# A change to a kernel

A Trainium2 kernel in raw Bass. Each change is traced through the code before it is run; then its result is given, and at the end why.

## The inputs

The reference program's inputs, by name, type and shape:

~~~text
x: float32 [8, 256, 128]
ctx_1024: float32 [8, 1601, 128]
mask_BxS2_bf0: bool [8, 1601]
g_xattn: float32 [1]
g_ffn: float32 [1]
L0_xattn_Wq: float32 [128, 1024]
L0_xattn_bq: float32 [1024]
L0_xattn_Wk: float32 [128, 1024]
L0_xattn_bk: float32 [1024]
L0_xattn_Wv: float32 [128, 1024]
L0_xattn_bv: float32 [1024]
L0_xattn_Wo: float32 [1024, 128]
L0_xattn_bo: float32 [128]
L0_ffn_W1: float32 [8, 128, 512]
L0_ffn_b1: float32 [8, 512]
L0_ffn_W2: float32 [8, 512, 128]
L0_ffn_b2: float32 [8, 128]
L0_ffn_Wr: float32 [128, 8]
L0_ffn_br: float32 [8]
~~~

## The kernel

This version passes the check below. Parts that the changes do not touch are left out, as marked.

~~~python
import concourse.bass as bass
from concourse import mybir
from contextlib import ExitStack
fp32 = mybir.dt.float32
bf16 = mybir.dt.bfloat16
i32 = mybir.dt.int32
u8 = mybir.dt.uint8
ALU = mybir.AluOpType
ACT = mybir.ActivationFunctionType
AX = mybir.AxisListType
P = 128
B, S, D = 8, 256, 128
SK = 1601
H, DK = 16, 64
E, F = 8, 512
QT = S // P
NT = B * QT
PAIRS = H // 2
FC = F // P
W3 = 3 * P
AHEAD = 3
SUMS = 2
SLOTS = 8
TSLOTS = 4
SCALE = DK ** -0.5
MASKED = -1e30 / SCALE
FLOOR = 5e29
EPS = 1e-5
RS_MAGIC = float(0x5F3759DF)
TAIL = SK - (SK // P) * P
FULL = SK // P
CAP = B * S + (QT + 1) * P
PADS = 2 * QT + 1
PADROW = E * CAP
ROW = 2 * D + 1
MT = (B * S + E * (P - 1)) // P
RING = 8
EARLY = ((B - 1) * S - E * (P - 1) + P - 1) // P
TURNS = (MT - EARLY) // RING
NTILES = MT + 1
assert (MT - EARLY) % RING == 0 and NTILES % RING == 0
NOBODY = 1 << 20
class Count:
    def __init__(self, engine, sem):
        self.engine, self.sem, self.base, self.n = engine, sem, 0, 0
    def up(self, instruction):
        instruction.then_inc(self.sem, 1)
        self.n += 1
    def wait(self):
        self.engine.wait_ge(self.sem, self.base + self.n)
    def enter(self, turn, each):
        self.fixed, self.base, self.n, self.each = self.base + self.n, self.base + self.n + turn * each, 0, each
    def leave(self, turns):
        assert self.n == self.each, (self.n, self.each)
        self.base, self.n = self.fixed + turns * self.each, 0
def settle(engine):
    engine.nop(nofuse=True)
def wait(engine, sem, value):
    if not isinstance(value, int) or value > 0:
        engine.wait_ge(sem, value)
def flamingo_layer(nc, x, ctx_in, mask, g_attn, g_ffn, wq, bq, wk, bk, wv, bv, wo, bo, w1, b1, w2, b2, wr, br, out):
    ctx = ExitStack()
    with ctx:
        def sb(name, shape, dt=fp32):
            return ctx.enter_context(nc.sbuf_tensor(name, shape, dt))
        def pb(name):
            return ctx.enter_context(nc.psum_tensor(name, [P, 512], fp32))
        def sem(name):
            return ctx.enter_context(nc.semaphore(name))
        sorted_rows = nc.dram_tensor("sorted_rows", (PADROW + P, ROW), fp32, kind="Internal").ap()
# ... lines 71 to 99 left out
        W2R = RING
        w_in = sb("w_in", [P, W2R * FC * D])
        wq_s, wk_s, wv_s = (w_in[:, i * H * DK:(i + 1) * H * DK] for i in range(3))
        wo_s = sb("wo_s", [P, PAIRS, D])
        B1_AT, W2_AT = F, F + FC
        PACK = W2_AT + FC * D
        packs = sb("packs", [P, E, PACK])
        w1_s = packs[:, :, 0:F]
        w2_s = packs[:, :, W2_AT:PACK].rearrange("p e (c d) -> p e c d", c=FC)
        wr_s = sb("wr_s", [P, E])
        NB = 3 * PAIRS + E * FC
        bias_rows = sb("bias_rows", [NB, P])
        bias_T = sb("bias_T", [P, NB])
        relu_b1 = sb("relu_b1", [P, E, FC])
        relu_col = sb("relu_col", [P, E, FC, E])
        others_p = sb("others_p", [P, E])
        ones_f = sb("ones_f", [P, E])
        eye = sb("eye", [P, E, E])
        br_all = sb("br_all", [P, E])
# ... lines 119 to 123 left out
        before = sb("before", [P, P], bf16)
# ... lines 125 to 166 left out
        count_1 = sb("count_1", [1, E])
        full_c = sb("full_c", [1, E, B * QT])
        tiles_e = sb("tiles_e", [1, E])
        tiles_to = sb("tiles_to", [1, E])
        jump = sb("jump", [1, E])
        passed = sb("passed", [1, NTILES, E])
        jumped = sb("jumped", [1, NTILES, E])
        tab_f = sb("tab_f", [1, 2, NTILES])
        tile_expert = sb("tile_expert", [1, NTILES], i32)
        tile_row = sb("tile_row", [1, NTILES], i32)
        pad_at = sb("pad_at", [1, E], i32)
        b2_s = sb("b2_s", [E, D])
        empty = sb("empty", [E, D])
        rest = sb("rest", [E, D])
        sel = sb("sel", [E, E, P])
        rest_all = sb("rest_all", [P, E, D])
        tile_in = sb("tile_in", [P, RING, ROW])
        tile_out = sb("tile_out", [P, RING, D])
        tile_T = sb("tile_T", [P, 2, P])
        w1_now = nat[:, :].rearrange("p (r n) -> p r n", r=W1R)
        w2_now = w_in[:, :].rearrange("p (r n) -> p r n", r=W2R)
        hidden = sb("hidden", [P, 2, F])
        ps_s = [pb("ps_s0"), pb("ps_s1")]
        ps_t = [pb("ps_t0"), pb("ps_t1")]
        ps_o = pb("ps_o")
        ps_q = pb("ps_q")
        ps_kv = pb("ps_kv")
        ps_w = pb("ps_w")
        ps_lg = ps_w[:, 0:QT * E].rearrange("p (t e) -> p t e", e=E)
        ps_rk = ps_w[:, 0:QT * E].rearrange("p (t e) -> p t e", e=E)
        ps_ct = ps_w[:, QT * E:QT * E + E]
        ps_wvo, ps_blind = ps_w[:, 0:D], ps_w[:, S:S + QT * B]
        ps_mean, ps_y = ps_w[:, 0:P], ps_w[:, P:P + D]
        kv_banks, q_banks = [ps_t[0], ps_t[1], ps_o], [ps_q, ps_kv, ps_w]
        ps_x = ps_s
        ps_h = ps_t
        ps_out = [ps_o, ps_kv]
        ps_c = ps_kv[0:E, 0:D]
        ps_rest = ps_kv[0:E, D:2 * D]
        ps_all = [ps_kv, ps_w]
        ld_x = [sem(f"ld_x{b}") for b in range(2)]
        ld_c = [sem(f"ld_c{b}") for b in range(2)]
        ld_wq, ld_wk, ld_wv = ([sem(f"ld_w{n}{half}") for half in range(2)] for n in "qkv")
        ld_wo, ld_mask0, ld_x1 = sem("ld_wo"), sem("ld_mask0"), sem("ld_x_second")
        ld_bias, ld_small, ld_mask, ld_ffn = sem("ld_bias"), sem("ld_small"), sem("ld_mask"), sem("ld_ffn")
        ld_ctx = sem("ld_ctx")
        ident_ready, const_ready = sem("ident_ready"), sem("const_ready")
        tails_zero = sem("tails_zero")
        pool_chain, dve_chain = sem("pool_chain"), sem("dve_chain")
        biasT_done, biasT_ready = sem("biasT_done"), sem("biasT_ready")
# ... lines 217 to 240 left out
        b1_ready, col_ready = sem("b1_ready"), sem("col_ready")
        empty_done, empty_kept, rest_done, rest_ready = (sem("empty_done"), sem("empty_kept"), sem("rest_done"),
                                                         sem("rest_ready"))
        rest_spread, rest_kept = sem("rest_spread"), sem("rest_kept")
# ... lines 245 to 255 left out
        def _(sp):
# ... lines 257 to 286 left out
            for e in range(E):
                sp.dma_start(w2_s[:, e], w2[e].rearrange("(c p) d -> p c d", p=P)).then_inc(ld_ffn, 16)
            sp.dma_start(b2_s[:, :], b2).then_inc(ld_ffn, 16)
            with sp.Fori(1, B) as b:
                sp.wait_ge(ctx_sum_ready, b)
                sp.dma_start(ctx_buf[:, 0:FULL], ctx_in[bass.ds(b, 1), 0:FULL * P, :].rearrange(
                    "o (p j) d -> p (o j) d", p=P)).then_inc(ld_ctx, 16)
                sp.dma_start(ctx_buf[0:TAIL, FULL:FULL + 1], ctx_in[bass.ds(b, 1), FULL * P:SK, :].rearrange(
                    "o p d -> p o d")).then_inc(ld_ctx, 16)
            sp.wait_ge(const_ready, CONSTS)
            sp.dma_start(sorted_rows[PADROW:PADROW + P, :], pad_rows[:, 0, :]).then_inc(padded, 16)
            sp.wait_ge(pad_ready, 1)
# ... lines 299 to 321 left out
        @block.gpsimd
        def _(pool):
            g = nc.gpsimd
            n = Count(pool, pool_chain)
            n.up(g.memset(ident[:, :], 0.0))
            n.wait()
            g.affine_select(out=ident[:, :], in_=ident[:, :], compare_op=ALU.not_equal, fill=1.0, base=0,
                            pattern=[[-1, P]], channel_multiplier=1).then_inc(ident_ready, 1)
            n.up(g.memset(causal[:, :], 0.0))
            n.up(g.memset(ones_b[:, :], 1.0))
            n.up(g.memset(ones_f[:, :], 1.0))
            n.up(g.memset(eye[:, :, :], 0.0))
            n.wait()
            for c0 in (0, 2 * P):
                g.affine_select(out=causal[:, c0:c0 + P], in_=causal[:, c0:c0 + P], compare_op=ALU.is_ge,
                                fill=MASKED, base=0, pattern=[[-1, P]], channel_multiplier=1
                                ).then_inc(const_ready, 1)
            g.affine_select(out=before[:, :], in_=ones_b[:, :], compare_op=ALU.is_gt, fill=0.0, base=0,
                            pattern=[[1, P]], channel_multiplier=-1).then_inc(const_ready, 1)
            g.memset(mean_w[:, :], 1.0 / SK).then_inc(const_ready, 1)
            g.memset(ones_r[:, :], 1.0).then_inc(const_ready, 1)
            g.memset(relu_b1[:, :, :], 0.0).then_inc(const_ready, 1)
            n.up(g.iota(iota_i[:, :], pattern=[[1, 64]], base=0, channel_multiplier=0))
            g.iota(token_ids[:, :], pattern=[[P, NT]], base=0, channel_multiplier=1).then_inc(const_ready, 1)
            g.memset(early_e[:, :], 0.0).then_inc(const_ready, 1)
            n.wait()
            g.tensor_scalar(e_less[:, :], iota_i[:, 0:E], -1000.0, None, ALU.add).then_inc(const_ready, 1)
            g.tensor_scalar(region[:, :], iota_i[:, 0:E], float(CAP), None, ALU.mult).then_inc(const_ready, 1)
            g.tensor_scalar(next_row[:, :], iota_i[:, 0:E], float(CAP), None, ALU.mult).then_inc(const_ready, 1)
            g.tensor_scalar(tile_f[:, :], iota_i[0:1, 0:NTILES], 1.0, None, ALU.mult).then_inc(const_ready, 1)
            g.tensor_scalar(steps_f[:, :], iota_i[0:1, 0:B * QT], float(P), None, ALU.mult
                            ).then_inc(const_ready, 1)
            g.affine_select(out=eye[:, :, :], in_=eye[:, :, :], compare_op=ALU.not_equal, fill=1.0, base=0,
                            pattern=[[1, E], [-1, E]], channel_multiplier=0).then_inc(const_ready, 1)
            g.affine_select(out=others_p[:, :], in_=ones_f[:, 0:E], compare_op=ALU.not_equal, fill=0.0, base=0,
                            pattern=[[-1, E]], channel_multiplier=1).then_inc(const_ready, 1)
            g.memset(ctx_buf[:, FULL, :], 0.0).then_inc(tails_zero, 1)
            pool.wait_ge(xnorm_ready, QT)
            n.up(g.memset(sel[:, :, :], 0.0))
            n.up(g.memset(pad_rows[:, :, :], 0.0))
            n.wait()
            g.affine_select(out=sel[:, :, :], in_=sel[:, :, :], compare_op=ALU.not_equal,
                            fill=1.0, base=0, pattern=[[-1, E], [0, P]], channel_multiplier=1
                            ).then_inc(const_ready, 1)
            g.memset(pad_rows[:, :, 2 * D:ROW].bitcast(i32), NOBODY).then_inc(const_ready, 1)
            def normalise(p, h, slot):
                if h == 0:
                    pool.wait_ge(inv_ready, p + 1)
                    settle(pool)
                for t, (lo, hi) in enumerate(((0, P), (P, W3))):
                    g.tensor_scalar(prob[:, slot, lo:hi], prob[:, slot, lo:hi], row_inv[:, slot, t:t + 1], 1.0,
                                    ALU.mult, ALU.mult).then_inc(prob_ready, 1)
            def sum_context(b):
                pool.wait_ge(ld_ctx, 32 * b + 32)
                g.tensor_tensor(ctx_buf[:, 0:6, :], ctx_buf[:, 0:6, :], ctx_buf[:, 6:12, :], ALU.add
                                ).then_inc(half_summed, 1)
                pool.wait_ge(half_summed, b + 1)
                g.tensor_tensor(ctx_buf[:, 9:12, :], ctx_buf[:, 0:3, :], ctx_buf[:, 3:6, :], ALU.add
                                ).then_inc(csum_ready, 1)
# ... lines 381 to 393 left out
            def scatter(b):
                pool.wait_ge(slots_ready, b + 1)
                settle(pool)
                for t in range(QT):
                    g.indirect_dma_start(out=sorted_rows[:, :],
                                         out_offset=bass.IndirectOffsetOnAxis(ap=slot_i[:, t:t + 1], axis=0),
                                         in_=rows[:, t, :], in_offset=None).then_inc(scattered, 16)
            def batch(b, first=False, last=False):
                for j in range(PAIRS):
                    if not (last and j >= PAIRS - SUMS):
                        for h in range(2):
                            normalise(8 * b + j + SUMS, h, (2 * (j + SUMS) + h) % SLOTS)
                    if j == (7 if first else 2 if last else 6):
# ... lines 407 to 409 left out
                        residual_of(b)
                    if j == 4 and not last:
                        sum_context(b + 1)
                    if j == (5 if last else 7) and not first:
                        if last:
                            pool.wait_ge(padded, 16 * (E + 1))
                        scatter(b - 1)
                    if first and j == 0:
                        sum_context(0)
            for j in range(SUMS):
# ... lines 420 to 428 left out
            def store(tile, r):
                pool.wait_ge(out_ready, tile + 1)
                settle(pool)
                g.indirect_dma_start(
                    out=out_rows, out_offset=bass.IndirectOffsetOnAxis(
                        ap=tile_in[:, r, 2 * D:ROW].bitcast(i32), axis=0),
                    in_=tile_out[:, r, :], in_offset=None, bounds_check=B * S - 1, oob_is_err=False
                ).then_inc(out_stored[r], 16)
# ... lines 437 to 447 left out
        def _(act):
            s = nc.scalar
            def context_now(b):
                act.wait_ge(ld_c[1], 16 * (B - 1))
                wait(act, inT_done, b)
                s.activation(ctx_now[:, :, :], ctx_nat[:, bass.ds(b * QT, QT), :], ACT.Copy
                             ).then_inc(ctxnow_ready, 1)
            def keep_inT(b):
                act.wait_ge(inT_done, b + 1)
                s.activation(in_T[:, :], ps_q[:, :], ACT.Copy).then_inc(inT_ready, 1)
            def keep_q(p, j, bank=ps_q):
                act.wait_ge(q_done, p + 1)
                s.activation(q_T[:, j, :], bank[:, 0:S], ACT.Identity,
                             bias=bias_T[:, j:j + 1]).then_inc(q_act, 1)
            def keep_kv(p, j, bank=ps_kv):
                act.wait_ge(kv_done, p - 1)
                s.activation(k_T[:, j, :], bank[:, 0:S], ACT.Identity,
                             bias=bias_T[:, PAIRS + j:PAIRS + j + 1]).then_inc(k_kept, 1)
                s.activation(v_nat[:, :, j * P:(j + 1) * P],
                             bank[:, S:2 * S].rearrange("p (t n) -> p t n", t=QT), ACT.Copy).then_inc(v_kept, 1)
            def keep_oT(b, p, j):
                act.wait_ge(pv_done, p + 1)
                wait(act, wo_done, b)
                s.activation(o_T[:, j, :], ps_o[:, 0:S], ACT.Identity,
                             bias=bias_T[:, 2 * PAIRS + j:2 * PAIRS + j + 1]).then_inc(oT_kept, 1)
            def exponential(p, h, slot):
                head = 2 * p + h
                act.wait_ge(max_ready, 2 * head + 2)
                wait(act, probT_done, head + 1 - SLOTS)
                for t, (lo, hi) in enumerate(((0, P), (P, W3))):
                    s.activation(prob[:, slot, lo:hi], masked[:, slot % 2, lo:hi], ACT.Exp,
                                 bias=neg_max[:, slot, t:t + 1], scale=-1.0,
                                 accum_out=row_sum[:, slot, t:t + 1]).then_inc(exp_done, 1)
            def keep_wvT(half):
                act.wait_ge(wvT_done, half + 1)
                s.activation(wv_T[:, half * (PAIRS // 2):(half + 1) * (PAIRS // 2), :],
                             ps_w[:, :].rearrange("p (c n) -> p c n", n=P), ACT.Copy).then_inc(wvT_kept, 1)
            def keep_wvo():
                act.wait_ge(wvo_done, 1)
                s.activation(wvo[:, :], ps_wvo, ACT.Copy).then_inc(wvo_kept, 1)
                s.activation(blind_col[:, :, :], ps_blind.rearrange("p (t b) -> p b t", t=QT), ACT.Copy
                             ).then_inc(blind_kept, 1)
            def keep_mean(b):
                act.wait_ge(mean_done, b + 1)
                s.activation(ctx_mean[:, :], ps_mean, ACT.Copy).then_inc(mean_kept, 1)
            def keep_y(b):
                act.wait_ge(y_done, b + 1)
                wait(act, residual_ready, b)
                s.activation(tg_mean[:, :], ps_y, ACT.Identity, scale=tg[:, 0:1]).then_inc(y_kept, 1)
            def keep_x2T(b):
                act.wait_ge(x2T_done, b + 1)
                s.activation(x2_T[:, :], ps_w[:, S:2 * S], ACT.Copy).then_inc(x2T_kept, 1)
# ... lines 500 to 538 left out
            def expert_of(tile):
                return act.value_load(tile_expert[0:1, tile:tile + 1], min_val=0, max_val=E - 1)
            def early_w1(tile):
                expert = expert_of(tile)
                act.wait_ge(residual_ready, B)
                s.activation(w1_now[:, tile, :], packs[:, bass.ds(expert, 1), 0:W2_AT], ACT.Copy
                             ).then_inc(w1_early, 1)
            def keep_rest(half):
                act.wait_ge(rest_spread, half + 1)
                s.activation(rest_all[:, half * (E // 2):(half + 1) * (E // 2), :],
                             ps_all[half][:, :].rearrange("p (e d) -> p e d", d=D), ACT.Copy).then_inc(rest_kept, 1)
            for i, b_ in enumerate((bq, bk, bv)):
                act.dma_start(bias_rows[i * PAIRS:(i + 1) * PAIRS, :],
# ... lines 552 to 558 left out
            def first_k(j):
                act.wait_ge(k01_done, j + 1)
                s.activation(k_T[:, j, :], kv_banks[j][:, 0:S], ACT.Identity,
                             bias=bias_T[:, PAIRS + j:PAIRS + j + 1]).then_inc(k_kept, 1)
            def first_v(j):
                act.wait_ge(v01_done, 1)
                s.activation(v_nat[:, :, j * P:(j + 1) * P],
                             ps_o[:, j * S:(j + 1) * S].rearrange("p (t n) -> p t n", t=QT), ACT.Copy
                             ).then_inc(v_kept, 1)
            def last_q(j):
                act.wait_ge(q_done, j + 1)
                s.activation(q_T[:, j, :], q_banks[j % 3][:, 0:S], ACT.Identity, bias=bias_T[:, j:j + 1]
                             ).then_inc(q_last, 1)
            def exponentials(p):
                for h in range(2):
                    exponential(p, h, 2 * p + h)
# ... lines 575 to 595 left out
            def keep_tileT(tile, r):
                act.wait_ge(tileT_done, tile + 1)
                s.activation(tile_T[:, r % 2, :], ps_x[r % 2][:, 0:P], ACT.Copy).then_inc(tileT_kept, 1)
            def keep_hidden(tile, r):
                act.wait_ge(h_done, tile + 1)
                for c in range(FC):
                    s.activation(hidden[:, r % 2, c * P:(c + 1) * P], ps_h[r % 2][:, c * P:(c + 1) * P], ACT.Relu,
                                 bias=w1_now[:, r % W1R, B1_AT + c:B1_AT + c + 1]).then_inc(h_kept, 1)
# ... lines 604 to 620 left out
        def _(dve):
            v = nc.vector
            n = Count(dve, dve_chain)
            def inverse_root_step(step, a, y, t, final):
                n.wait()
                if step == 0:
                    n.up(v.tensor_scalar(y.bitcast(i32), a.bitcast(i32), -0.5, RS_MAGIC, ALU.mult, ALU.add))
                elif step % 3 == 1:
                    n.up(v.tensor_tensor(t, y, y, ALU.mult))
                elif step % 3 == 2:
                    n.up(v.scalar_tensor_tensor(out=t, in0=t, scalar=-0.5, in1=a, op0=ALU.mult, op1=ALU.mult))
                else:
                    n.up(v.scalar_tensor_tensor(out=final if step == 9 else y, in0=t, scalar=1.5, in1=y,
                                                op0=ALU.add, op1=ALU.mult))
            def norm_stats(b):
                for t in range(b * QT, (b + 1) * QT):
                    n.up(v.bn_stats(stats[:, t, :], x_nat[:, t, :]))
            def norm_sums(b):
                n.wait()
                for t in range(b * QT, (b + 1) * QT):
                    n.up(v.bn_aggr(mv[:, t, :], stats[:, t, :]))
            def norm_scales(lo, hi, step):
                if step == 0:
                    n.wait()
                    n.up(v.tensor_scalar(rs_a[:, lo:hi], mv[:, lo:hi, 1], EPS, None, ALU.add))
                elif step < 11:
                    inverse_root_step(step - 1, rs_a[:, lo:hi], rs_y[:, lo:hi], rs_t[:, lo:hi], rstd[:, lo:hi])
                else:
                    n.wait()
                    n.up(v.scalar_tensor_tensor(out=nmr[:, lo:hi], in0=mv[:, lo:hi, 0], scalar=-1.0,
                                                in1=rstd[:, lo:hi], op0=ALU.mult, op1=ALU.mult))
            def normalise_x(b):
                wait(dve, inT_done, b)
                for t in range(QT):
                    i = b * QT + t
                    v.tensor_scalar(x_norm[:, t, :], x_nat[:, bass.ds(i, 1), :], rstd[:, bass.ds(i, 1)],
                                    nmr[:, bass.ds(i, 1)], ALU.mult, ALU.add).then_inc(xnorm_ready, 1)
            def mask_of(b):
                for lo, hi, keys in ((0, P, P), (P, W3, S)):
                    n.up(v.scalar_tensor_tensor(out=mask_now[:, lo:hi], in0=mask_all[:, bass.ds(b, 1), 0:keys],
                                                scalar=MASKED, in1=causal[:, lo:hi], op0=ALU.mult, op1=ALU.add))
                n.wait()
            def maximum(p, h, slot):
                head = 2 * p + h
                dve.wait_ge(scores_done, p + 1)
                wait(dve, exp_done, 2 * (head - 1))
                settle(dve)
                for t, (lo, hi) in enumerate(((0, P), (P, W3))):
                    v.tensor_tensor_reduce(out=masked[:, slot % 2, lo:hi], in0=ps_s[slot % 2][:, lo:hi],
                                           in1=mask_now[:, lo:hi], scale=-SCALE, scalar=FLOOR, op0=ALU.add,
                                           op1=ALU.min, accum_out=neg_max[:, slot, t:t + 1]).then_inc(max_ready, 1)
            def fix_sums(p, slot):
                dve.wait_ge(exp_done, 4 * p + 4)
                n.up(v.tensor_scalar(row_fix[:, slot:slot + 2, :], row_sum[:, slot:slot + 2, :], 1e-30, None,
                                     ALU.max))
            def invert_sums(p, slot):
                wait(dve, prob_ready, 4 * (p + 1) - 2 * SLOTS)
                n.wait()
                v.reciprocal(row_inv[:, slot:slot + 2, :], row_fix[:, slot:slot + 2, :]).then_inc(inv_ready, 1)
            def keep_probT(p, h, slot):
                head = 2 * p + h
                dve.wait_ge(probT_done, head + 1)
                wait(dve, pv_done, p - 1)
                v.tensor_copy(prob_T[:, slot % TSLOTS, :], ps_t[slot % 2][:, 0:W3]).then_inc(probT_kept, 1)
# ... lines 685 to 756 left out
            def sum_context(b):
                dve.wait_ge(csum_ready, b + 1)
                wait(dve, mean_done, b)
                v.reduce_sum(ctx_sum[:, :], ctx_buf[:, 9:13, :].rearrange("p j d -> p d j"), AX.X
                             ).then_inc(ctx_sum_ready, 1)
            def bias_columns(step):
                b1_T = bias_T[:, 3 * PAIRS:NB].rearrange("p (e c) -> p e c", e=E)
                if step == 0:
                    n.up(v.tensor_scalar(relu_b1[:, :, :], b1_T, 0.0, None, ALU.max))
                    v.tensor_copy(packs[:, :, B1_AT:W2_AT], b1_T).then_inc(b1_ready, 1)
                else:
                    n.wait()
                    v.tensor_tensor(relu_col[:, :, :, :], relu_b1[:, :, :, None].to_broadcast([P, E, FC, E]),
                                    eye[:, :, None, :].to_broadcast([P, E, FC, E]), ALU.mult).then_inc(col_ready, 1)
            def tiles_so_far(extra):
                n.up(v.scalar_tensor_tensor(out=count_1[:, :], in0=next_row[0:1, :], scalar=float(extra),
                                            in1=region[0:1, :], op0=ALU.add, op1=ALU.subtract))
                n.wait()
                n.up(v.tensor_tensor(full_c[:, :, :], count_1[:, :, None].to_broadcast([1, E, B * QT]),
                                     steps_f[:, None, :].to_broadcast([1, E, B * QT]), ALU.is_gt))
                n.wait()
                n.up(v.reduce_sum(tiles_e[:, :], full_c[:, :, :], AX.X))
            def passed_by(k0, k1):
                K = k1 - k0
                n.up(v.tensor_tensor(passed[:, 0:K, :], tile_f[:, 0:K, None].to_broadcast([1, K, E]),
                                     tiles_to[:, None, :].to_broadcast([1, K, E]), ALU.is_ge))
            def jumps_of(k0, k1):
                K = k1 - k0
                n.up(v.reduce_sum(tab_f[:, 0, k0:k1], passed[:, 0:K, :], AX.X))
                n.up(v.tensor_tensor(jumped[:, 0:K, :], passed[:, 0:K, :], jump[:, None, :].to_broadcast([1, K, E]),
                                     ALU.mult))
            def expert_and_jump(k0, k1):
                n.up(v.reduce_sum(tab_f[:, 1, k0:k1], jumped[:, 0:k1 - k0, :], AX.X))
                n.up(v.tensor_scalar(tile_expert[:, k0:k1], tab_f[:, 0, k0:k1], float(E - 1), None, ALU.min))
            def first_rows(k0, k1):
                n.up(v.scalar_tensor_tensor(out=tab_f[:, 1, k0:k1], in0=tile_f[:, 0:k1 - k0], scalar=float(P),
                                            in1=tab_f[:, 1, k0:k1], op0=ALU.mult, op1=ALU.add))
            def early_table(step):
                n.wait()
                if step == 0:
                    tiles_so_far(1 - P)
                elif step == 1:
                    n.up(v.tensor_tensor_scan(tiles_to[:, :], ones_r[0:1, 0:E], tiles_e[:, :], 0.0, ALU.mult, ALU.add))
                    n.up(v.tensor_scalar(jump[:, :], tiles_e[:, :], -float(P), float(CAP), ALU.mult, ALU.add))
                elif step == 2:
                    passed_by(0, EARLY)
                    n.up(v.tensor_tensor(before_e[:, :], tiles_e[:, :], tiles_to[:, :], ALU.subtract))
                elif step == 3:
                    jumps_of(0, EARLY)
                    n.up(v.tensor_scalar(before_e[:, :], before_e[:, :], float(EARLY), None, ALU.add))
                elif step == 4:
                    expert_and_jump(0, EARLY)
                    n.up(v.scalar_tensor_tensor(out=early_e[:, 0:E], in0=before_e[:, :], scalar=0.0,
                                                in1=tiles_e[:, :], op0=ALU.max, op1=ALU.min))
                elif step == 5:
                    first_rows(0, EARLY)
                    n.up(v.tensor_tensor(jump_late[:, :], early_e[:, 1:E + 1], early_e[:, 0:E], ALU.subtract))
                    n.up(v.tensor_scalar(start_late[:, :], early_e[:, 0:1], float(P), None, ALU.mult))
                elif step == 6:
                    n.up(v.tensor_scalar(tile_row[:, 0:EARLY], tab_f[:, 1, 0:EARLY], float(PADROW), None, ALU.min))
                    n.up(v.tensor_scalar(jump_late[:, :], jump_late[:, :], float(P), float(CAP), ALU.mult, ALU.add))
                elif step == 7:
                    v.engine_nop().then_inc(early_table_ready, 1)
# ... lines 820 to 842 left out
            def expert_of(tile):
                return dve.value_load(tile_expert[0:1, bass.ds(tile, 1)], min_val=0, max_val=E - 1)
            experts = {}
            def early_w2(tile):
                if tile == 0:
                    dve.wait_ge(early_table_ready, 1)
                    dve.wait_ge(ld_ffn, 16 * (E + 2))
                    dve.wait_ge(q_done, 8 * B)
                    dve.wait_ge(kv_done, 8 * B - 2)
                expert = experts[tile] = expert_of(tile)
                v.tensor_copy(w2_now[:, tile, :], packs[:, bass.ds(expert, 1), W2_AT:PACK]).then_inc(w2_ready, 1)
            def between(b, j, at, first, last):
# ... lines 855 to 880 left out
                if here == 0:
                    n.wait()
                    v.tensor_copy(pad_at[:, :], next_row[0:1, :]).then_inc(pad_ready, 1)
                for step in LAST_NORM.get(here, ()):
                    second_norm(b - 1, step)
                for step in LAST_CHOOSE.get(here, ()):
                    choose(b - 1, step)
                for step in LAST_PLACE.get(here, ()):
                    place(b - 1, step)
                for step in LAST_TABLE.get(here, ()):
                    early_table(step)
                if here == 6 * REST_AT - 1:
                    dve.wait_ge(empty_done, 1)
                    v.tensor_tensor(empty[:, :], ps_c, b2_s[:, :], ALU.add).then_inc(empty_kept, 1)
                if here == 6 * REST_AT + 5:
                    dve.wait_ge(rest_done, 1)
                    v.tensor_tensor(rest[:, :], ps_rest, b2_s[:, :], ALU.add).then_inc(rest_ready, 1)
                if 38 <= here < 38 + EARLY:
                    early_w2(here - 38)
            def batch(b, first=False, last=False):
                for j in range(PAIRS):
                    p = 8 * b + j
                    ahead = not (last and j >= PAIRS - AHEAD)
                    if j == 0 and not last:
                        normalise_x(b + 1)
                    if not (last and j >= PAIRS - SUMS):
                        fix_sums(p + SUMS, 2 * (j + SUMS) % SLOTS)
                        invert_sums(p + SUMS, 2 * (j + SUMS) % SLOTS)
# ... lines 909 to 912 left out
                    for h in range(2):
                        if not (last and j == PAIRS - 1):
                            keep_probT(p + 1, h, (2 * j + 2 + h) % SLOTS)
                        between(b, j, 2 + h, first, last)
                    between(b, j, 4, first, last)
                    between(b, j, 5, first, last)
                    if j == PAIRS - AHEAD - 1 and not last:
                        dve.wait_ge(max_ready, 4 * 8 * (b + 1))
                        mask_of(b + 1)
# ... lines 922 to 934 left out
            dve.wait_ge(ld_mask0, 16)
            dve.wait_ge(const_ready, 2)
            mask_of(0)
            dve.wait_ge(biasT_ready, 1)
            def first_q(j):
                dve.wait_ge(q_done, j + 1)
                v.tensor_scalar(q_T[:, j, :], q_banks[j % 3][:, 0:S], bias_T[:, j:j + 1], None, ALU.add
                                ).then_inc(q_first, 1)
            def first_maximum(p):
                for h in range(2):
                    maximum(p, h, 2 * p + h)
            def first_sums(p):
                fix_sums(p, 2 * p)
                invert_sums(p, 2 * p)
            def next_norm(*steps):
                for step in steps:
                    norm_scales(QT, 2 * QT, step)
# ... lines 952 to 973 left out
            dve.wait_ge(ld_mask, 16 * 2)
            dve.wait_ge(const_ready, CONSTS)
            n.wait()
            batch(0, first=True)
            dve.wait_ge(ld_small, 16 * 5)
            dve.wait_ge(const_ready, CONSTS)
            with dve.Fori(1, B - 1) as b:
                n.enter(b - 1, PER_BATCH)
# ... lines 982 to 984 left out
            def weights_of(tile, r, part):
                if part == 0:
                    wait(dve, h_kept, FC * (tile - W1R + 1))
                    v.tensor_copy(w1_now[:, r % W1R, :], packs[:, bass.ds(expert, 1), 0:W2_AT]).then_inc(w1_ready, 1)
                else:
                    wait(dve, y2_done, tile - W2R + 1)
                    v.tensor_copy(w2_now[:, r % W2R, :], packs[:, bass.ds(expert, 1), W2_AT:PACK]
                                  ).then_inc(w2_ready, 1)
            def rest_to(tile, r, turn, expert):
                dve.wait_ge(tile_loaded[r], 16 * turn + 16)
                v.scalar_tensor_tensor(out=tile_in[:, r, 0:D], in0=rest_all[:, bass.ds(expert, 1), :],
                                       scalar=tg[:, 1:2], in1=tile_in[:, r, 0:D], op0=ALU.mult, op1=ALU.add
                                       ).then_inc(based, 1)
            def finish(tile, r):
                dve.wait_ge(y2_done, tile + 1)
                dve.wait_ge(based, tile + 1)
                v.scalar_tensor_tensor(out=tile_out[:, r, :], in0=ps_out[r % 2][:, 0:D], scalar=tg[:, 1:2],
                                       in1=tile_in[:, r, 0:D], op0=ALU.mult, op1=ALU.add).then_inc(out_ready, 1)
            def early_rest(tile):
                rest_to(tile, tile, 0, experts[tile])
# ... lines 1005 to 1044 left out
        def _(pe):
            t_ = nc.tensor
            def mm(out_, lhsT, rhs, start=True, stop=True, loose=False):
                return t_.matmul(out_, lhsT, rhs, start=start, stop=stop, skip_group_check=loose)
            def input_transposes(b):
                pe.wait_ge(xnorm_ready, 2 * b + 2)
                pe.wait_ge(ctxnow_ready, b)
                all_q_kept(b - 1)
                for t in range(QT):
                    t_.transpose(ps_q[:, t * P:(t + 1) * P], x_norm[:, t, :], ident[:, :])
                for t in range(QT):
                    last = t_.transpose(ps_q[:, S + t * P:S + (t + 1) * P], ctx_now[:, t, :], ident[:, :])
                last.then_inc(inT_done, 1)
            def all_q_kept(b):
                if isinstance(b, int) and b == 0:
                    pe.wait_ge(q_first, PAIRS - 2)
                    pe.wait_ge(q_last, 2)
                else:
                    pe.wait_ge(q_act, PAIRS * b)
            def q_kept(b, j):
                pe.wait_ge(q_act, PAIRS * (b - 1) + j + 1)
            def project_q(b, j):
                if j == 0:
                    pe.wait_ge(inT_ready, b + 1)
                    all_q_kept(b - 1)
                else:
                    q_kept(b, j - 1)
                mm(ps_q[:, 0:S], wq_s[:, j * P:(j + 1) * P], xT).then_inc(q_done, 1)
            def keys_and_values(j, bank):
                mm(bank[:, 0:S], wk_s[:, j * P:(j + 1) * P], cT)
                for t in range(QT):
                    last = mm(bank[:, S + t * P:S + (t + 1) * P], cT[:, t * P:(t + 1) * P],
                              wv_s[:, j * P:(j + 1) * P])
                last.then_inc(kv_done, 1)
            def project_kv(b, j):
                p = 8 * b + j
                pe.wait_ge(k_kept, p)
                pe.wait_ge(v_kept, p)
                keys_and_values(j, ps_kv)
            def first_k(j):
                mm(kv_banks[j][:, 0:S], wk_s[:, j * P:(j + 1) * P], cT).then_inc(k01_done, 1)
            def first_v(j):
                for t in range(QT):
                    last = mm(ps_o[:, j * S + t * P:j * S + (t + 1) * P], cT[:, t * P:(t + 1) * P],
                              wv_s[:, j * P:(j + 1) * P])
                if j == 1:
                    last.then_inc(v01_done, 1)
            def first_kv(j):
                if j < 4:
                    pe.wait_ge(k_kept, j - 1)
                elif j == 4:
                    pe.wait_ge(v_kept, 2)
                    pe.wait_ge(ld_wk[1], 16)
                    pe.wait_ge(ld_wv[1], 16)
                else:
                    pe.wait_ge(k_kept, j - 2)
                    pe.wait_ge(v_kept, j - 2)
                keys_and_values(j, kv_banks[(j - 2) % 3])
            def first_q(j):
                if j % (PAIRS // 2) == 0:
                    pe.wait_ge(ld_wq[j // (PAIRS // 2)], 16)
                wait(pe, q_first, j - 2)
                mm(q_banks[j % 3][:, 0:S], wq_s[:, j * P:(j + 1) * P], xT).then_inc(q_done, 1)
            def scores(p, j, b):
                pe.wait_ge(k_kept, p + 1)
# ... lines 1110 to 1122 left out
            def transpose_probs(p, h, slot):
                head = 2 * p + h
                pe.wait_ge(prob_ready, 2 * head + 2)
                wait(pe, probT_kept, head - 1)
                for i in range(3):
                    last = t_.transpose(ps_t[slot % 2][:, i * P:(i + 1) * P], prob[:, slot, i * P:(i + 1) * P],
                                        ident[:, :])
                last.then_inc(probT_done, 1)
            def values(p, j):
                pe.wait_ge(probT_kept, 2 * p + 2)
                pe.wait_ge(v_kept, p + 1)
                wait(pe, oT_kept, p)
                for t in range(QT):
                    for h in range(2):
                        slot = (2 * j + h) % TSLOTS
                        last = mm(ps_o[h * DK:(h + 1) * DK, t * P:S],
                                  v_nat[:, t, (2 * j + h) * DK:(2 * j + h + 1) * DK],
                                  prob_T[:, slot, t * S:t * S + S - t * P], start=t == 0, stop=t == QT - 1)
                last.then_inc(pv_done, 1)
            def output_projection(b):
                wait(pe, slots_ready, b)
                pe.wait_ge(y_kept, b + 1)
                for c in range(PAIRS):
                    if c >= PAIRS - 2:
                        pe.wait_ge(oT_kept, 8 * b + c + 1)
                    for t in range(QT):
                        last = mm(ps_w[:, t * P:(t + 1) * P], o_T[:, c, t * P:(t + 1) * P], wo_s[:, c, :],
                                  start=c + t == 0, stop=c == PAIRS - 1, loose=True)
                last.then_inc(wo_done, 1)
            def norm_transposes(b, upto):
                pe.wait_ge(rows_ready, 2 * b + 2)
                wait(pe, y_kept, upto)
                for t in range(QT):
                    last = t_.transpose(ps_w[:, S + t * P:S + (t + 1) * P], rows[:, t, D:2 * D], ident[:, :])
                last.then_inc(x2T_done, 1)
            def router(b):
                pe.wait_ge(x2T_kept, b + 1)
                for t in range(QT):
                    last = mm(ps_lg[:, t, :], x2_T[:, t * P:(t + 1) * P], wr_s[:, :])
                last.then_inc(logits_done, 1)
            def ranks(b):
                pe.wait_ge(choice_ready, b + 1)
                mm(ps_rk[:, 0, :], before[:, :], choice_b[:, 0, :])
                mm(ps_rk[:, 1, :], before[:, :], choice_b[:, 1, :], stop=False)
                mm(ps_rk[:, 1, :], ones_b[:, :], choice_b[:, 0, :], start=False)
                mm(ps_ct, ones_b[:, :], choice_b[:, 0, :], stop=False)
                mm(ps_ct, ones_b[:, :], choice_b[:, 1, :], start=False).then_inc(rank_done, 1)
            def wv_transposes(half):
                wait(pe, wvT_kept, half)
                for i in range(PAIRS // 2):
                    c = half * (PAIRS // 2) + i
                    last = t_.transpose(ps_w[:, i * P:(i + 1) * P], wv_s[:, c * P:(c + 1) * P], ident[:, :])
                last.then_inc(wvT_done, 1)
            def wv_through_wo():
                pe.wait_ge(wvT_kept, 2)
                pe.wait_ge(ld_wo, 16)
                pe.wait_ge(blind_ready, 1)
                for c in range(PAIRS):
                    mm(ps_wvo, wv_T[:, c, :], wo_s[:, c, :], start=c == 0, stop=c == PAIRS - 1)
                for t in range(QT):
                    last = t_.transpose(ps_blind[:, t * B:(t + 1) * B], blind[:, t * P:(t + 1) * P], ident[0:B, 0:B])
                last.then_inc(wvo_done, 1)
            def mean_of(b):
                pe.wait_ge(ctx_sum_ready, b + 1)
                wait(pe, x2_ready, 2 * b)
                mm(ps_mean, ctx_sum[:, :], mean_w[:, :]).then_inc(mean_done, 1)
            def mean_through_wvo(b):
                pe.wait_ge(mean_kept, b + 1)
                mm(ps_y, ctx_mean[:, :], wvo[:, :]).then_inc(y_done, 1)
            def last_projection(c):
                b = B - 1
                if c == 0:
                    all_q_kept(b)
                pe.wait_ge(oT_kept, 8 * b + c + 1)
                for t in range(QT):
                    last = mm(ps_q[:, t * P:(t + 1) * P], o_T[:, c, t * P:(t + 1) * P], wo_s[:, c, :],
                              start=c + t == 0, stop=c == PAIRS - 1, loose=True)
                if c == PAIRS - 1:
                    last.then_inc(wo_done, 1)
            def rest_product():
                pe.wait_ge(empty_kept, 1)
                mm(ps_rest, others_p[0:E, :], empty[:, :]).then_inc(rest_done, 1)
            def rest_everywhere():
                pe.wait_ge(rest_ready, 1)
                pe.wait_ge(slots_ready, B - 1)
                for half in range(2):
                    for i in range(E // 2):
                        last = mm(ps_all[half][:, i * D:(i + 1) * D], sel[:, half * (E // 2) + i, :], rest[:, :])
                    last.then_inc(rest_spread, 1)
            def empty_product(e):
                if e == 0:
                    pe.wait_ge(b1_ready, 1)
                    pe.wait_ge(col_ready, 1)
                    pe.wait_ge(ld_ffn, 16 * (E + 2))
                    pe.wait_ge(v_kept, 8 * B)
                for c in range(FC):
                    last = mm(ps_c, relu_col[:, e, c, :], w2_s[:, e, c, :], start=e + c == 0,
                              stop=e + c == E + FC - 2)
                if e == E - 1:
                    last.then_inc(empty_done, 1)
            def tile_transpose(tile, r):
                pe.wait_ge(tile_loaded[r], 16 * (tile // RING) + 16)
                wait(pe, tileT_kept, tile - 1)
                t_.transpose(ps_x[r % 2][:, 0:P], tile_in[:, r, D:2 * D], ident[:, :]).then_inc(tileT_done, 1)
            def batch(b, first=False, last=False):
                for j in range(PAIRS):
                    p = 8 * b + j
                    if not (last and j >= PAIRS - AHEAD):
                        scores(p + AHEAD, (j + AHEAD) % PAIRS, b + (j + AHEAD) // PAIRS)
                    for h in range(2):
                        if not (last and j == PAIRS - 1):
                            transpose_probs(p + 1, h, (2 * j + 2 + h) % SLOTS)
                    if not last and j > 0:
                        project_q(b + 1, j - 1)
                        project_kv(b + 1, j - 1)
                    if first and 2 <= j < 4:
                        wv_transposes(j - 2)
                    if first and j == 4:
                        wv_through_wo()
                    if j == (5 if first else 0 if last else 1):
# ... lines 1243 to 1245 left out
                        mean_of(b)
                    if j == (6 if first else 1 if last else 2):
                        mean_through_wvo(b)
                    if j == 6 and not first and not last:
                        ranks(b - 1)
                    if last:
                        if j == 2:
                            norm_transposes(b - 1, b + 1)
                        if j == 3:
                            router(b - 1)
                        if j == 4:
                            ranks(b - 1)
                        for e in EMPTY_AT.get(j, ()):
                            empty_product(e)
                        if j == REST_AT:
                            rest_product()
                        if j == REST_AT + 1:
                            rest_everywhere()
                    values(p, j)
                    if last and j > 0:
                        last_projection(j - 1)
                    if j == 0 and not last:
                        input_transposes(b + 1)
                    if j == 3 and not first and not last:
                        norm_transposes(b - 1, b + 1)
                    if j == 4 and not first and not last:
                        router(b - 1)
                if last:
# ... lines 1274 to 1316 left out
            for j in range(5, PAIRS):
                first_q(j)
            pe.wait_ge(const_ready, CONSTS)
            pe.wait_ge(v_kept, PAIRS - 1)
            for h in range(2):
# ... lines 1322 to 1328 left out
            def first_product(tile, r, early=False):
                pe.wait_ge(tileT_kept, tile + 1)
                if early:
                    pe.wait_ge(w1_early, tile + 1)
                else:
                    pe.wait_ge(w1_ready, tile + 1 - EARLY)
                wait(pe, h_kept, FC * (tile - 1))
                for c in range(FC):
                    last = mm(ps_h[r % 2][:, c * P:(c + 1) * P], w1_now[:, r % W1R, c * P:(c + 1) * P],
                              tile_T[:, r % 2, :])
                last.then_inc(h_done, 1)
            def second_product(tile, r):
                wait(pe, out_ready, tile - 1)
                for c in range(FC):
                    pe.wait_ge(h_kept, FC * tile + c + 1)
                    last = mm(ps_out[r % 2][:, 0:D], hidden[:, r % 2, c * P:(c + 1) * P],
                              w2_now[:, r % W2R, c * D:(c + 1) * D], start=c == 0, stop=c == FC - 1)
                last.then_inc(y2_done, 1)
            first_product(0, 0, True)
# ... lines 1348 to 1360 left out
                second_product(tile - 1, tile - 1)
            pe.wait_ge(w2_ready, EARLY)
            second_product(EARLY - 1, EARLY - 1)
            tile_transpose(EARLY, EARLY % RING)
            for tile in range(EARLY, MT):
                first_product(tile, tile % RING)
                tile_transpose(tile + 1, (tile + 1) % RING)
                if tile > EARLY:
                    pe.wait_ge(w2_ready, tile)
                    second_product(tile - 1, (tile - 1) % RING)
            pe.wait_ge(w2_ready, MT)
            second_product(MT - 1, (MT - 1) % RING)
EMPTY_AT = {0: (0, 1, 2), 1: (3, 4), 2: (5, 6), 3: (7,)}
REST_AT = 4
LAST_NORM = {0: (0,), 1: (1,), 2: (2, 3), 3: (4, 5), 4: (6, 7), 5: (8, 9), 6: (10, 11), 7: (12, 13), 8: (14,), 9: (15,)}
LAST_CHOOSE = {21: (0, 1), 22: (2, 3), 23: (4, 5)}
LAST_PLACE = {27: (0, 1), 28: (2, 3)}
LAST_TABLE = {29: (0, 1), 30: (2, 3), 31: (4, 5), 32: (6, 7)}
HALF = H * DK // 2
LN_AT = 3
SOON = 2
CONSTS = 17
PER_BATCH = 37
_INS = ['x', 'ctx_1024', 'mask_BxS2_bf0', 'g_xattn', 'g_ffn', 'L0_xattn_Wq', 'L0_xattn_bq', 'L0_xattn_Wk', 'L0_xattn_bk',
        'L0_xattn_Wv', 'L0_xattn_bv', 'L0_xattn_Wo', 'L0_xattn_bo', 'L0_ffn_W1', 'L0_ffn_b1', 'L0_ffn_W2', 'L0_ffn_b2',
        'L0_ffn_Wr', 'L0_ffn_br']
def kernel(**inputs):
    import numpy as np
    import concourse.bacc as bacc
    from concourse.bass_utils import run_bass_kernel_spmd
    nc = bacc.Bacc("TRN2", target_bir_lowering=False, num_devices=1)
    arrays, args = {}, []
    for name in _INS:
        a = np.ascontiguousarray(inputs[name])
        arrays[f"in_{name}"] = a
        args.append(nc.dram_tensor(f"in_{name}", a.shape, mybir.dt.from_np(a.dtype), kind="ExternalInput").ap())
    result = nc.dram_tensor("out_0", (B, S, D), fp32, kind="ExternalOutput").ap()
# ... lines 1398 to 1401 left out
~~~

## The check

Each version is built for the chip and then run in the instruction-level simulator with its race detector on. The run must end, and the outputs must be finite and agree with the reference within bounds. A version can fail by a data race, a semaphore race, a deadlock, NaN or inf, wrong values, a read of memory that it has not written, or a refusal by the build. The simulator fills memory that was never written with NaN and refuses most reads of bytes that still belong to an earlier tile.

## Change 1, to the kernel above

~~~diff
--- before.py
+++ after.py
@@ -176,7 +176,7 @@
         tile_row = sb("tile_row", [1, NTILES], i32)
         pad_at = sb("pad_at", [1, E], i32)
         b2_s = sb("b2_s", [E, D])
-        empty = sb("empty", [E, D])
+        empty = sb("empty", [P, D])
         rest = sb("rest", [E, D])
         sel = sb("sel", [E, E, P])
         rest_all = sb("rest_all", [P, E, D])
@@ -201,7 +201,7 @@
         ps_x = ps_s
         ps_h = ps_t
         ps_out = [ps_o, ps_kv]
-        ps_c = ps_kv[0:E, 0:D]
+        ps_c = [ps_kv[g * QUAD:g * QUAD + E, 0:D] for g in range(P // QUAD)]
         ps_rest = ps_kv[0:E, D:2 * D]
         ps_all = [ps_kv, ps_w]
         ld_x = [sem(f"ld_x{b}") for b in range(2)]
@@ -353,17 +353,22 @@
                             ).then_inc(const_ready, 1)
             g.affine_select(out=eye[:, :, :], in_=eye[:, :, :], compare_op=ALU.not_equal, fill=1.0, base=0,
                             pattern=[[1, E], [-1, E]], channel_multiplier=0).then_inc(const_ready, 1)
-            g.affine_select(out=others_p[:, :], in_=ones_f[:, 0:E], compare_op=ALU.not_equal, fill=0.0, base=0,
-                            pattern=[[-1, E]], channel_multiplier=1).then_inc(const_ready, 1)
+            n.up(g.affine_select(out=others_p[:, :], in_=ones_f[:, 0:E], compare_op=ALU.not_equal, fill=0.0, base=0,
+                                 pattern=[[-1, E]], channel_multiplier=1))
             g.memset(ctx_buf[:, FULL, :], 0.0).then_inc(tails_zero, 1)
             pool.wait_ge(xnorm_ready, QT)
             n.up(g.memset(sel[:, :, :], 0.0))
             n.up(g.memset(pad_rows[:, :, :], 0.0))
+            for q in range(QUAD, P, QUAD):
+                n.wait()
+                n.up(g.affine_select(out=others_p[:, :], in_=others_p[:, :], compare_op=ALU.not_equal, fill=0.0, base=-q,
+                                     pattern=[[-1, E]], channel_multiplier=1))
             n.wait()
             g.affine_select(out=sel[:, :, :], in_=sel[:, :, :], compare_op=ALU.not_equal,
                             fill=1.0, base=0, pattern=[[-1, E], [0, P]], channel_multiplier=1
                             ).then_inc(const_ready, 1)
             g.memset(pad_rows[:, :, 2 * D:ROW].bitcast(i32), NOBODY).then_inc(const_ready, 1)
+            g.memset(empty[:, :], 0.0).then_inc(const_ready, 1)
             def normalise(p, h, slot):
                 if h == 0:
                     pool.wait_ge(inv_ready, p + 1)
@@ -891,7 +896,9 @@
                     early_table(step)
                 if here == 6 * REST_AT - 1:
                     dve.wait_ge(empty_done, 1)
-                    v.tensor_tensor(empty[:, :], ps_c, b2_s[:, :], ALU.add).then_inc(empty_kept, 1)
+                    v.tensor_tensor(empty[0:E, :], ps_c[0], b2_s[:, :], ALU.add).then_inc(empty_kept, 1)
+                    for q in range(1, P // QUAD):
+                        v.tensor_copy(empty[q * QUAD:q * QUAD + E, :], ps_c[q]).then_inc(empty_kept, 1)
                 if here == 6 * REST_AT + 5:
                     dve.wait_ge(rest_done, 1)
                     v.tensor_tensor(rest[:, :], ps_rest, b2_s[:, :], ALU.add).then_inc(rest_ready, 1)
@@ -1200,8 +1207,8 @@
                 if c == PAIRS - 1:
                     last.then_inc(wo_done, 1)
             def rest_product():
-                pe.wait_ge(empty_kept, 1)
-                mm(ps_rest, others_p[0:E, :], empty[:, :]).then_inc(rest_done, 1)
+                pe.wait_ge(empty_kept, P // QUAD)
+                mm(ps_rest, others_p[:, :], empty[:, :]).then_inc(rest_done, 1)
             def rest_everywhere():
                 pe.wait_ge(rest_ready, 1)
                 pe.wait_ge(slots_ready, B - 1)
@@ -1209,16 +1216,18 @@
                     for i in range(E // 2):
                         last = mm(ps_all[half][:, i * D:(i + 1) * D], sel[:, half * (E // 2) + i, :], rest[:, :])
                     last.then_inc(rest_spread, 1)
-            def empty_product(e):
-                if e == 0:
+            def empty_products(half):
+                if half == 0:
                     pe.wait_ge(b1_ready, 1)
                     pe.wait_ge(col_ready, 1)
                     pe.wait_ge(ld_ffn, 16 * (E + 2))
                     pe.wait_ge(v_kept, 8 * B)
                 for c in range(FC):
-                    last = mm(ps_c, relu_col[:, e, c, :], w2_s[:, e, c, :], start=e + c == 0,
-                              stop=e + c == E + FC - 2)
-                if e == E - 1:
+                    for q in range(P // QUAD):
+                        e = half * (P // QUAD) + q
+                        last = mm(ps_c[q], relu_col[:, e, c, :], w2_s[:, e, c, :], start=half + c == 0,
+                                  stop=half == 1 and c == FC - 1)
+                if half == 1:
                     last.then_inc(empty_done, 1)
             def tile_transpose(tile, r):
                 pe.wait_ge(tile_loaded[r], 16 * (tile // RING) + 16)
@@ -1255,8 +1264,8 @@
                             router(b - 1)
                         if j == 4:
                             ranks(b - 1)
-                        for e in EMPTY_AT.get(j, ()):
-                            empty_product(e)
+                        if j < 2:
+                            empty_products(j)
                         if j == REST_AT:
                             rest_product()
                         if j == REST_AT + 1:
@@ -1370,7 +1379,6 @@
                     second_product(tile - 1, (tile - 1) % RING)
             pe.wait_ge(w2_ready, MT)
             second_product(MT - 1, (MT - 1) % RING)
-EMPTY_AT = {0: (0, 1, 2), 1: (3, 4), 2: (5, 6), 3: (7,)}
 REST_AT = 4
 LAST_NORM = {0: (0,), 1: (1,), 2: (2, 3), 3: (4, 5), 4: (6, 7), 5: (8, 9), 6: (10, 11), 7: (12, 13), 8: (14,), 9: (15,)}
 LAST_CHOOSE = {21: (0, 1), 22: (2, 3), 23: (4, 5)}
@@ -1379,6 +1387,7 @@
 HALF = H * DK // 2
 LN_AT = 3
 SOON = 2
+QUAD = 32
 CONSTS = 17
 PER_BATCH = 37
 _INS = ['x', 'ctx_1024', 'mask_BxS2_bf0', 'g_xattn', 'g_ffn', 'L0_xattn_Wq', 'L0_xattn_bq', 'L0_xattn_Wk', 'L0_xattn_bk',
~~~

### Trace

1. The hunks in order.
 - `empty` grows from `[E, D]` to `[P, D]` (8 to 128 partitions).
 - `ps_c` becomes four views of bank `ps_kv`, at partitions 0:8, 32:40, 64:72 and 96:104, columns 0:128.
 - Pool: the first `others_p` select reports on `pool_chain` instead of `const_ready`; three in-place selects with `base=-32, -64, -96` follow; a memset of `empty` increments `const_ready`.
 - DVE: one add into `empty[0:8]` and three copies into `empty[32q:32q+8]`, four increments of `empty_kept`.
 - PE: `rest_product` waits for 4 and contracts over 128 partitions. `empty_products(half)` replaces `empty_product(e)` and is called at j = 0 and 1 of the last batch.
 - `EMPTY_AT` goes and `QUAD = 32` arrives.

2. Does `CONSTS = 17` still match? Increments in order: causal 1 and 2, `before` 3, `mean_w` 4, `ones_r` 5, `relu_b1` 6, `token_ids` 7, `early_e` 8, `e_less` 9, `region` 10, `next_row` 11, `tile_f` 12, `steps_f` 13, `eye` 14. Formerly `others_p` was 15, `sel` 16, `pad_rows` 17. Now `sel` is 15, `pad_rows` 16, `empty` 17. The total stays 17, and the printed early wait `dve.wait_ge(const_ready, 2)` concerns the causal pair, whose place did not move.

3. Is `others_p` complete before PE reads it? It no longer raises `const_ready`. The first select is an `n.up`, as are the memsets of `sel` and `pad_rows`. Trip q=32 does `n.wait()` on all of these, then selects and counts; q=64 and q=96 each wait for the previous one. A final `n.wait()` precedes the `sel` select. Reaching `const_ready` 17 therefore needs the `sel` select, which was issued only after all four `others_p` writes had finished. PE holds `pe.wait_ge(const_ready, CONSTS)` before its batches. The Trainium skill's GPSIMD page warns that consecutive Pool instructions are no barrier between cores; the waits cover that. The in-place selects also touch the same partition's bytes only.

4. Could the extra Pool counts upset `pool_chain` later? `Count.wait` uses `base + n`, and `enter` folds the current `n` into `base`, so a larger starting value carries through. Pool still waits only on its own earlier increments.

5. Are the values of `others_p` right? First select: 0 where p = e. Next: the fill 0.0 is taken where -q + p - e = 0, so p = q + e. At q=96, rows 96 to 103 get zero on their diagonal. Other cells remain 1.0, including rows 8 to 31 and their like. Those meet `empty` rows that hold 0.0 from the memset, so they add nothing. No row of either operand is unwritten.

6. Who orders the `empty` memset before the DVE writes? The memset is increment 17, and DVE executes `dve.wait_ge(const_ready, CONSTS)` before `batch(0, first=True)`; the writes lie in the last batch. A late memset cannot erase the data. PE's own wait covers rows 8 to 31, 40 to 63 and so on.

7. `empty_products` by hand. Half 0, c=0: q=0 to 3 give e=0 to 3, each with start=True. c=1 to 3 have start=False. Half 1, c=0: e=4 to 7, `half + c` = 1, start=False. The last is c=3, q=3, e=7, with stop=True on each q at c=3. Thus 2 × 4 × 4 = 32 products, as E × FC before. `relu_col[:, e, c, :]` has only column e nonzero, so quadrant q holds row q from expert q and row 4+q from expert 4+q; its six other rows are exact zeros. Summing quadrants gives each expert once.

8. Do four open groups in one bank destroy each other? The PSUM page says that `first_mm` clears the 2 KiB bank only on the 32-partition quadrants written, and that groups in different quadrants are independent. M=8 rounds up to 32, so 0-31, 32-63, 64-95 and 96-127 are disjoint. Does the group check dislike interleaving, as `loose` is False? `values` already opens `ps_o[0:64]` and `ps_o[64:128]` with start at t=0 and closes both at t=1, also without `loose`. That exercises the check with partition-disjoint open groups.

9. Is another writer or reader on `ps_kv` during j=0 to 3 of the last batch? The newly used partitions 32 and up were last read by `keep_kv`. `pe.wait_ge(v_kept, 8 * B)` covers the V copy of pair 63, and ACT's K copy precedes it in strict FIFO and touches the same bank through instructions counted by `k_kept`, which scores of those pairs require. The last batch has no `project_kv` because of `not last`. Its printed products go to `ps_w`, `ps_o`, `ps_q` and `ps_t`; scores are partly omitted, but `maximum` reads them from `ps_s`. The pending sums survive between j=0 and j=1.

10. Are these matmuls legal? lhsT is `[128, 8]` fp32 at partition 0, rhs is `[128, 128]`, and the output starts at 0, 32, 64 or 96 with 8 partitions. The TensorE page permits column tiles at 0/32/64/96 as taken from the output's start partition. All four share one row tile, so the collision between different row tiles does not arise; different column tiles may share a bank. Start 96 is new among the printed matmuls: `values` uses only 0 and 64. The skill's rule admits it, while a stricter helper in the builder cannot be seen.

11. Does `empty_done` cover all quadrants? It sits on the last of 32 matmuls, q=3. The TensorE page states that matmuls start and complete in program order, also across tiles. DVE waits for 1 before reading `ps_c[0]`, so all four are finished.

12. DVE operands: the add has one PSUM input and one SBUF input, both at partition 0, within the one-PSUM-input limit. The copies run PSUM 32q to SBUF 32q with 8 partitions, fp32, aligned. They write disjoint partitions, so no ordering is needed among them. `b2_s` is loaded: PE waited for `ld_ffn` 16 × (E + 2) before the work behind `empty_done`. No GpSimd instruction touches PSUM.

13. Is the count of `empty_kept` exact? One add plus q=1, 2, 3 makes 4, and `P // QUAD` is 128 // 32 = 4. Waiting for all 4 leaves no choice of increments. `rest_product` then writes `ps_kv[0:8, 128:256]` with start, clearing quadrant 0's bits only, after every `ps_c` read has completed. It contracts K=128 over both fully written operands.

14. Does the sum equal the old one? Old row e was the sum over e' ≠ e of (product e' + b2[e']). New: quadrant 0 rows carry b2 plus their part; quadrants 1 to 3 carry parts only. The mask removes row e in every quadrant. `rest` adds b2[e] afterwards as before. Only fp32 summation order differs, and by adding exact zeros.

15. Can the earlier work deadlock? Half 0 at j=0 has the same four waits `empty_product(0)` had at j=0. Half 1 has none. DVE waits for `empty_done` at here = 23 (j=3, last slot), and PE reaches j=4 needing `empty_kept`. PE issued the products at j=1, needing nothing from that DVE point. `rest_everywhere` later overwrites `ps_kv` after `rest_ready`. Removed `EMPTY_AT` has no printed use left, and `QUAD` is defined at module level before `kernel` is called.

16. SBUF: the skill's Bass-level rule of per-partition reservation means `[8, 128]` and `[128, 128]` fp32 both take 512 bytes per partition, so space does not change.

    Correction on wording: the reservation over all 128 partitions is the allocator's rule; the SBUF page itself does not state it. The growth is nil or tiny either way.

17. Parts of `between`, `batch`, `scores` and other functions are omitted; nothing is inferred from them. No printed fault was found. The riskiest new access is the matmul into `ps_kv[96:104]` inside an open bank, closed by the per-quadrant clearing and the legal column tile at 96. The remaining doubt is a builder refusal of start 96. The forecast is a pass.

Verdict before the run: it passes the check (chance of passing: 77 in 100).

### Result

The version passed the check.

## Why change 1 passed

A near version failed with a data race:

~~~text
RaceCondition: Serialization hazard (Pool instruction with Q7 core 2 reading SBUF partitions 32-47 then Pool instruction with Q7 core 0 reading SBUF partitions 32-47): the earlier instruction is Pool instruction #27 and engine Pool is only synchronized with Pool instructions through #19 when the current instruction issues; two Q7 cores both reading, or both writing, the same 16 SBUF partitions at the same time can corrupt data and hang the Pool engine (seen on trn2 hardware). Make the Pool engine wait for the earlier instruction's completion before it issues the current one.
Earlier instruction:
[cut]
~~~

From that version to this one:

~~~diff
--- before.py
+++ after.py
@@ -332,5 +332,4 @@
             n.up(g.memset(ones_f[:, :], 1.0))
             n.up(g.memset(eye[:, :, :], 0.0))
-            n.up(g.memset(empty[:, :], 0.0))
             n.wait()
             for c0 in (0, 2 * P):
@@ -355,11 +354,14 @@
             g.affine_select(out=eye[:, :, :], in_=eye[:, :, :], compare_op=ALU.not_equal, fill=1.0, base=0,
                             pattern=[[1, E], [-1, E]], channel_multiplier=0).then_inc(const_ready, 1)
-            for q in range(0, P, QUAD):
-                g.affine_select(out=others_p[q:q + QUAD, :], in_=ones_f[q:q + QUAD, 0:E], compare_op=ALU.not_equal,
-                                fill=0.0, base=0, pattern=[[-1, E]], channel_multiplier=1).then_inc(const_ready, 1)
+            n.up(g.affine_select(out=others_p[:, :], in_=ones_f[:, 0:E], compare_op=ALU.not_equal, fill=0.0, base=0,
+                                 pattern=[[-1, E]], channel_multiplier=1))
             g.memset(ctx_buf[:, FULL, :], 0.0).then_inc(tails_zero, 1)
             pool.wait_ge(xnorm_ready, QT)
             n.up(g.memset(sel[:, :, :], 0.0))
             n.up(g.memset(pad_rows[:, :, :], 0.0))
+            for q in range(QUAD, P, QUAD):
+                n.wait()
+                n.up(g.affine_select(out=others_p[:, :], in_=others_p[:, :], compare_op=ALU.not_equal, fill=0.0, base=-q,
+                                     pattern=[[-1, E]], channel_multiplier=1))
             n.wait()
             g.affine_select(out=sel[:, :, :], in_=sel[:, :, :], compare_op=ALU.not_equal,
@@ -367,4 +369,5 @@
                             ).then_inc(const_ready, 1)
             g.memset(pad_rows[:, :, 2 * D:ROW].bitcast(i32), NOBODY).then_inc(const_ready, 1)
+            g.memset(empty[:, :], 0.0).then_inc(const_ready, 1)
             def normalise(p, h, slot):
                 if h == 0:
@@ -1386,5 +1389,5 @@
 SOON = 2
 QUAD = 32
-CONSTS = 20
+CONSTS = 17
 PER_BATCH = 37
 _INS = ['x', 'ctx_1024', 'mask_BxS2_bf0', 'g_xattn', 'g_ffn', 'L0_xattn_Wq', 'L0_xattn_bq', 'L0_xattn_Wk', 'L0_xattn_bk',
~~~

The place that could most easily break is the building of `others_p` on Pool. The near version built it in four instructions, each on `others_p[q:q + QUAD, :]`. By the message's rule, Pool cores are counted from the operand's start partition, so a select that starts at partition 32 has core 0 reading partitions 32-47. An earlier Pool instruction over the full range has core 2 reading the same partitions. The select had no wait in front of it: the message says Pool was synchronized only through #19 while the earlier instruction was #27. The later instruction is the q=32 select, the only printed one of the four whose core 0 reads partitions 32-47. The message gives the earlier one only by number, cores and partitions; the `eye` select, eight printed Pool compute instructions after the `iota` that the last wait covers, fits #27 against #19.

The passing version starts every one of these selects at partition 0: `out=others_p[:, :], in_=others_p[:, :]`, with `base=-q` moving the zero to p = q + e. Each core keeps its own partitions. The in-place selects also have `n.wait()` in front of each. The rule comes from the message.

The rest holds because the four `ps_c` groups lie in separate 32-partition quadrants, where the PSUM page makes clearing independent, and because `empty` is zeroed before `const_ready` reaches 17, for which DVE waits before its first batch. Whether a wait alone would have saved the sliced form was not run.

On a chip. No chip run of this version is shown, and a pass in the simulator leaves that open.

The trace in hindsight. Steps 3 and 5 carried the verdict on `others_p`: the waits chain the four selects, and the zeros fall at p = q + e. Step 3 treated only stale bytes between cores; it noted that the selects "touch the same partition's bytes only", but did not name the rule that start partitions renumber the cores, which the near version broke. The recounts hold: `const_ready` 17, 32 products, `empty_kept` 4. Step 8 reasoned from `values` about the group check, and step 17 left start partition 96 open; the pass settles both for this builder and simulator. Step 9 noted that `scores` is partly left out and leaned on its printed wait and on `maximum` reading `ps_s`.

To carry over. When a Pool instruction is cut into partition slices, check the start partition of each operand against earlier unfinished Pool instructions, since the cores are counted from that start; full-range instructions with a shifted `base` keep each core on its own partitions.
